# A change to a kernel

A Trainium2 kernel in raw Bass for eight cores. Each change is traced through the code before it is run; then its result is given, and at the end why.

## The inputs

From the reference program:

~~~python
kernel_name = 'mk_seq_postln_d4_jaxref_r8_f7c715'
~~~

The reference program's inputs, by name, type and shape, before any split over the cores:

~~~text
L0_attn_x: float32 [4, 512, 128]
L0_attn_W_in: float32 [128, 512]
L0_attn_b_in: float32 [512]
L0_attn_conv_w: float32 [256, 1, 4]
L0_attn_conv_b: float32 [256]
L0_attn_A: float32 [256, 16]
L0_attn_C: float32 [256, 16]
L0_attn_Dp: float32 [256]
L0_attn_W_out: float32 [256, 128]
L0_attn_b_out: float32 [128]
L0_ffn_router_w: float32 [128, 8]
L0_ffn_router_bias: float32 []
L0_ffn_gate_w: float32 [8, 128, 64]
L0_ffn_up_w: float32 [8, 128, 64]
L0_ffn_down_w: float32 [8, 64, 128]
L0_ffn_s_gate_w: float32 [128, 256]
L0_ffn_s_up_w: float32 [128, 256]
L0_ffn_s_down_w: float32 [256, 128]
L1_attn_w_in: float32 [128, 128]
L1_attn_w_out: float32 [128, 128]
L1_attn_w_gate: float32 [128, 128]
L1_attn_b_gate: float32 [128]
L1_attn_log_decay: float32 [64]
L1_attn_frequency: float32 [64]
L1_attn_coupling: float32 [4, 16, 16]
L1_attn_w_mlp1: float32 [512, 128]
L1_attn_b_mlp1: float32 [512]
L1_attn_w_mlp2: float32 [128, 512]
L1_attn_b_mlp2: float32 [128]
L1_attn_ln1_g: float32 [128]
L1_attn_ln1_b: float32 [128]
L1_attn_ln2_g: float32 [128]
L1_attn_ln2_b: float32 [128]
L1_ffn_W_fc: float32 [512, 128]
L1_ffn_ln_w: float32 [512]
L1_ffn_ln_b: float32 [512]
L1_ffn_W_proj: float32 [128, 512]
L2_attn_wq: float32 [1024, 128]
L2_attn_bq: float32 [1024]
L2_attn_wk: float32 [1024, 128]
L2_attn_bk: float32 [1024]
L2_attn_wv: float32 [1024, 128]
L2_attn_bv: float32 [1024]
L2_attn_wo: float32 [128, 1024]
L2_attn_bo: float32 [128]
L2_ffn_W1: float32 [128, 512]
L2_ffn_b1: float32 [512]
L2_ffn_W2: float32 [512, 128]
L2_ffn_b2: float32 [128]
L3_attn_Wq: float32 [128, 128]
L3_attn_bq: float32 [128]
L3_attn_Wk: float32 [128, 128]
L3_attn_bk: float32 [128]
L3_attn_Wv: float32 [128, 128]
L3_attn_bv: float32 [128]
L3_attn_Wo: float32 [128, 128]
L3_attn_bo: float32 [128]
L3_attn_Wfc: float32 [128, 128]
L3_attn_bfc: float32 [128]
L3_attn_proj: float32 [16, 8]
L3_ffn_Wqkv: float32 [6, 128, 3072]
L3_ffn_q_scale: float32 [6, 64]
L3_ffn_k_scale: float32 [6, 64]
L3_ffn_Wo: float32 [6, 1024, 128]
L3_ffn_ln_g: float32 [6, 128]
L3_ffn_ln_b: float32 [6, 128]
L3_ffn_W1: float32 [6, 128, 682]
L3_ffn_b1: float32 [6, 682]
L3_ffn_W2: float32 [6, 341, 128]
L3_ffn_b2: float32 [6, 128]
~~~

## The kernel

This version passes the check below. Parts that the changes do not touch are left out, as marked.

~~~python
from contextlib import ExitStack, contextmanager
from functools import partial
import numpy as np
import concourse.bass as bass
from concourse import mybir
F32 = mybir.dt.float32
BF16 = mybir.dt.bfloat16
I32 = mybir.dt.int32
ALU = mybir.AluOpType
ACT = mybir.ActivationFunctionType
AX_X = mybir.AxisListType.X
ds = bass.ds
P = 128
CORES, BATCHES = 8, 4
SHARED = CORES // BATCHES
B, L, D = 1, 512, 128
# ... lines 17 to 42 stand in the diff
        self.r = sb("norm_sum", [P, NT, D])
        self.stats = sb("norm_stats", [P, NT, 6])
        self.moments = sb("norm_moments", [P, NT, 2])
        self.veps = sb("norm_veps", [P, NT])
        self.rstd = sb("norm_rstd", [P, NT])
WARM_START, WARM_MIX, WARM_CHECK, WARM_EXPERTS, WARM_NORM, WARM_GATE, WARM_LAYERS = 9, 2, 4, 16, 8, 18, 12
# ... lines 49 to 57 left out
def pool_rstd(e, s, nb, half, eps=LN_EPS, round_=0):
    for i, (first, end) in enumerate(ROOTS):
        tiles, n = slice(first, end), len(ROOTS) * round_ + i + 1
        e.wait_ge(s["moments_ready"], NT * round_ + end)
        e.tensor_scalar(nb.veps[:, tiles], nb.moments[:, tiles, 1], eps, None, ALU.add).then_inc(s["eps_added"], 1)
        e.wait_ge(s["eps_added"], n)
        e.tensor_tensor(nb.rstd[:, tiles], nb.veps[:, tiles], half.to_broadcast([P, end - first]), ALU.pow).then_inc(s["rstd_ready"], 1)
def vector_normalize(e, s, nb, value, out, round_=0, signal=None):
    for i, (first, end) in enumerate(ROOTS):
        e.wait_ge(s["rstd_ready"], len(ROOTS) * round_ + i + 1)
        for t in range(first, end):
# ... lines 69 to 71 left out
E0 = 256
NS = 16
TAPS = 4
SCAN_STEPS = 8
NEWTON_STEPS = 7
CHECKED = NEWTON_STEPS - 2
NEWTON_TOLERANCE = 4e-6
ROWS = 32
PARTS0 = P // ROWS
STEPS0 = L // PARTS0
EC = E0 // P
def recurrence_stage(nc, ps, x_dram, xT_dram, x_all, W, C, CE, half, nb, next_xT, zeros, eg, ternary, ident_bf, mask_bf):
    with ExitStack() as ctx:
        sbl = lambda n, shape, dtype=F32: ctx.enter_context(nc.sbuf_tensor(n, shape, dtype))
        xT = sbl("r_xT", [P, TAPS - 1 + L])
        mixed = sbl("r_mixed", [P, EC, TAPS, ROWS])
        mix = sbl("r_mix", [P, TAPS * ROWS])
        tap_bias = sbl("r_tap_bias", [P, EC, TAPS])
        bias = sbl("r_bias", [P, EC, TAPS - 1 + STEPS0])
        taps = sbl("r_taps", [P, EC, TAPS])
        skip_bias = sbl("r_skip_bias", [P, EC])
        diagonal = sbl("r_diagonal", [P, EC, TAPS, P])
        down = sbl("r_down", [P, P])
        u_first = sbl("r_u_first", [P, 1])
        xp = sbl("r_xp", [P, EC, TAPS - 1 + L])
        sig = sbl("r_sig", [P, EC, L])
        y = sbl("r_y", [P, EC, L])
        xb = sbl("r_x_biased", [P, NT, D])
        h = sbl("r_h", [P, 1 + STEPS0])
        arg, fun, square, slope, residual, step, spare = (
            sbl(f"r_newton_{n}", [P, STEPS0]) for n in ("arg", "fun", "square", "slope", "residual", "step", "spare"))
        norm2, small = sbl("r_newton_norm2", [P, 1]), sbl("r_newton_small", [P, 1])
        rows_small = sbl("r_newton_rows_small", [1, 1], I32)
        powers = PowerBuffers(sbl)
        u = ps[5][:, 0:STEPS0]
        starts, rows_small_psum = ps[0][:, 0:1], ps[0][0:1, 256:257]
# ... lines 108 to 126 stand in the diff
                e.wait_ge(s["w_rest"], 16)
                e.wait_ge(s["early_loaded"], 16)
            @block.tensor
# ... lines 130 to 142 stand in the diff
                    if k == 0:
                        e.wait_ge(s["down_ready"], 1)
                        e.wait_ge(s["h_ready"], 1)
                    else:
                        e.wait_ge(s["step_ready"], k)
                    end = h[:, STEPS0:] if k == 0 else step[:, STEPS0 - 1:]
                    e.matmul(starts, down[:], end, start=(k == 0), stop=True, skip_group_check=True).then_inc(s["start_ready"], 1)
                e.wait_ge(s["zeros_ready"], 1)
                keep_warm(e, zeros, ps[7], WARM_START)
                e.wait_ge(s["w_loaded"], 16)
                e.wait_ge(s["mixed_ready"], 1)
                for c in range(EC):
                    mm = e.matmul(ps[6][:, 0:TAPS * ROWS], W["L0_W_in_turned"][:, c * P:(c + 1) * P],
                                  mixed[:, c].rearrange("p k n -> p (k n)"), start=(c == 0), stop=(c == EC - 1))
                mm.then_inc(s["mix_psum"], 1)
                keep_warm(e, zeros, ps[7], WARM_MIX)
                e.wait_ge(s["x_pad_zero"], 1)
                e.wait_ge(s["xT_loaded"], 16)
                e.wait_ge(s["mix_ready"], 1)
                for j in range(PARTS0):
                    for k in range(TAPS):
                        e.matmul(u[ROWS * j:ROWS * (j + 1)], mix[:, ROWS * k:ROWS * (k + 1)], xT[:, STEPS0 * j + k:STEPS0 * (j + 1) + k],
                                 start=(k == 0), stop=False, skip_group_check=True)
                e.wait_ge(s["bias_ready"], 1)
                for j in range(PARTS0):
                    first = 0 if j == 0 else TAPS - 1
                    for c in range(EC):
                        mm = e.matmul(u[ROWS * j:ROWS * (j + 1)], W["L0_A"][:, ROWS * c:ROWS * (c + 1)], bias[:, c, first:first + STEPS0],
# ... lines 171 to 191 stand in the diff
                    for j in range(PARTS0):
                        mm = e.matmul(y_psum(c, j), W["L0_CT"][ROWS * j:ROWS * (j + 1), c * P:(c + 1) * P], h[ROWS * j:ROWS * (j + 1), 1:],
                                      start=False, stop=True, skip_group_check=True)
                        if c == EC - 1:
                            mm.then_inc(s["ch_psum"], 1)
                for t in range(NT):
                    e.wait_ge(s["y_ready"], EC * (t + 1))
                    for c in range(EC):
                        mm = e.matmul(out[t], y[:, c, t * P:(t + 1) * P], W["L0_W_out"][:, c * P:(c + 1) * P], start=(c == 0),
                                      stop=(c == EC - 1))
# ... lines 202 to 207 left out
            def _(e):
                e.memset(zeros[:], 0.0).then_inc(s["zeros_ready"], 1)
                e.memset(xT[:, 0:TAPS - 1], 0.0).then_inc(s["x_pad_zero"], 1)
                e.memset(xp[:, :, 0:TAPS - 1], 0.0).then_inc(s["xp_pad_zero"], 1)
                e.memset(h[:, 0:1], 0.0).then_inc(s["h_zero"], 1)
                e.wait_ge(s["w_loaded"], 16)
                all_taps = [P, EC, TAPS, ROWS]
# ... lines 215 to 223 stand in the diff
                e.tensor_copy(u_first[:], u[:, 0:1]).then_inc(s["u_copied"], 1)
                e.wait_ge(s["u_copied"], 1)
                for k in range(NEWTON_STEPS):
                    e.wait_ge(s["start_ready"], k + 1)
                    e.tensor_tensor(arg[:, 0:1], u_first[:], starts, ALU.add).then_inc(s["arg_ready"], 1)
                    if k:
# ... lines 230 to 247 stand in the diff
                e.wait_ge(s["step_ready"], NEWTON_STEPS)
                e.tensor_tensor(h[:, 1:], h[:, 1:], step[:], ALU.add).then_inc(s["h_ready"], 1)
                e.wait_ge(s["skip_bias_ready"], 1)
                e.wait_ge(s["sig_ready"], EC)
                for j in range(PARTS0):
                    e.wait_ge(s["ch_psum"], j + 1)
                    for c in range(EC):
                        part = slice(STEPS0 * j, STEPS0 * (j + 1))
# ... lines 256 to 261 left out
            def _(e):
                def biased(c):
                    e.wait_ge(s["xp_psum"], c + 1)
                    e.activation(xp[:, c, TAPS - 1:], ps[3 + c][:], ACT.Identity, bias=W["L0_b_in"][:, c:c + 1]).then_inc(s["xp_ready"], 1)
                def opened(c):
                    e.wait_ge(s["z_psum"], c + 1)
                    e.activation(sig[:, c], ps[6 + c][:], ACT.Sigmoid, bias=W["L0_b_in"][:, EC + c:EC + c + 1]).then_inc(s["sig_ready"], 1)
                e.preload_act_table_set("sigmoid_and_others")
                e.wait_ge(s["w_loaded"], 16)
                e.activation(powers.mag[:], W["L1_log_decay"], ACT.Sigmoid).then_inc(s["mag_ready"], 1)
                e.preload_act_table_set("trig_and_small")
                e.wait_ge(s["mix_psum"], 1)
                e.activation(mix[:], ps[6][:, 0:TAPS * ROWS], ACT.Copy).then_inc(s["mix_ready"], 1)
                scalar_sines(e, s, powers)
                e.wait_ge(s["h_zero"], 1)
# ... lines 277 to 282 stand in the diff
                    e.activation(square[:], fun[:], ACT.Square).then_inc(s["square_ready"], 1)
                    if k < EC:
                        biased(k)
                    elif k < 2 * EC:
                        opened(k - EC)
# ... lines 288 to 295 stand in the diff
                    e.wait_ge(s["h_ready"], NEWTON_STEPS + 1)
                    for j in range(PARTS0):
                        if j:
                            e.dma_start(h[ROWS:, 0:1], h[0:P - ROWS, STEPS0:]).then_inc(s["part_moved"], 16)
                            e.wait_ge(s["part_moved"], 16 * j)
                        with e.Fori(0, STEPS0 // SCAN_STEPS) as i:
# ... lines 302 to 307 left out
                            e.sem_clear(s["h_step"])
                e.sem_inc(s["scan_done"], 1)
                e.wait_ge(s["w_rest"], 16)
                for i in range(2):
                    if i:
                        e.wait_ge(s["parts_ready"], i)
# ... lines 314 to 319 stand in the diff
                then = counted(e, s["bias_step"])
                e.memset(down[:, 0:ROWS], 0.0).then_inc(s["down_zero"], 1)
                e.wait_ge(s["w_loaded"], 16)
                by_tap = lambda name: W[name].rearrange("p (c k) -> p c k", k=TAPS)
                per_tap = lambda column: column.unsqueeze(2).to_broadcast([P, EC, TAPS])
                then(e.tensor_tensor(tap_bias[:], by_tap("L0_conv_w"), per_tap(W["L0_b_in"][:, 0:EC]), ALU.mult))
                then(e.tensor_tensor(bias[:, :, 0], W["L0_conv_b"], tap_bias[:, :, TAPS - 1], ALU.add))
                for k in range(1, TAPS):
                    then(e.tensor_tensor(bias[:, :, k], bias[:, :, k - 1], tap_bias[:, :, TAPS - 1 - k], ALU.add))
                e.tensor_copy(bias[:, :, TAPS:], bias[:, :, TAPS - 1:TAPS].to_broadcast([P, EC, STEPS0 - 1])).then_inc(s["bias_ready"], 1)
                e.wait_ge(s["c_loaded"], 16)
                e.wait_ge(s["down_zero"], 1)
                e.tensor_copy(down[:, ROWS:], C["ident"][:, 0:P - ROWS]).then_inc(s["down_ready"], 1)
                e.tensor_tensor(taps[:], by_tap("L0_conv_w"), per_tap(W["L0_Dp"]), ALU.mult).then_inc(s["taps_ready"], 1)
                e.tensor_tensor(skip_bias[:], W["L0_conv_b"], W["L0_Dp"], ALU.mult).then_inc(s["skip_bias_ready"], 1)
                e.wait_ge(s["taps_ready"], 1)
                square_taps = [P, TAPS, P]
                for c in range(EC):
                    e.tensor_tensor(diagonal[:, c], C["ident"].unsqueeze(1).to_broadcast(square_taps),
# ... lines 339 to 344 stand in the diff
                e.tensor_copy(mask_bf[:], CE["causal_mask"]).then_inc(s["masks_ready"], 1)
                pool_rstd(e, s, nb, half)
KS = 64
CH = 64
NCH = L // CH
# ... lines 350 to 353 left out
POWER_SIGNALS = " phase_step mag_ready rest_ready sines_ready hold_ready power_step joined_psum joined_ready"
class Eigen:
    def __init__(self, sb):
        self.cos = sb("eig_cos", [P, CH])
        self.sin = sb("eig_sin", [P, CH])
        self.minus_sin = sb("eig_minus_sin", [P, CH])
        self.decay = sb("eig_decay", [P, NCH, CH])
        self.joined = sb("eig_joined", [P, D])
class PowerBuffers:
    def __init__(self, sb):
        self.phase, self.turns, self.rest, self.half, self.sq, self.sin, self.hold = (
            sb(f"pow_{k}", [P, CH]) for k in ("phase", "turns", "rest", "half", "sq", "sin", "hold"))
        self.mag = sb("pow_mag", [P, 1])
def counted(e, semaphore):
    n = [0]
    def then(i):
        n[0] += 1
# ... lines 371 to 379 stand in the diff
    then(e.scalar_tensor_tensor(b.rest[:], b.turns[:], -TWO_PI_2, b.rest[:], ALU.mult, ALU.add))
    then(e.scalar_tensor_tensor(b.rest[:], b.turns[:], -TWO_PI_3, b.rest[:], ALU.mult, ALU.add))
    e.tensor_scalar(b.rest[:], b.rest[:], 3.1415925, -3.1415925, ALU.min, ALU.max).then_inc(s["rest_ready"], 1)
def scalar_sines(e, s, b):
    e.wait_ge(s["rest_ready"], 1)
# ... lines 385 to 396 stand in the diff
    if step == 1:
# ... lines 398 to 404 stand in the diff
def tensor_join(e, s, W, joined):
    e.matmul(joined, W["L1_coupling"], W["L1_w_out"], start=True, stop=True).then_inc(s["joined_psum"], 1)
def scalar_joined(e, s, eg, joined):
    e.wait_ge(s["joined_psum"], 1)
    e.activation(eg.joined[:], joined, ACT.Copy).then_inc(s["joined_ready"], 1)
# ... lines 410 to 413 left out
class TernaryBuffers:
    def __init__(self, sb):
        self.part, self.total, self.gamma, self.rgamma = (sb(f"ter_{k}", [P, 2]) for k in ("part", "total", "gamma", "rgamma"))
        self.absolute, self.above, self.below = (sb(f"ter_{k}", [P, HID3]) for k in ("absolute", "above", "below"))
# ... lines 418 to 422 left out
def scalar_total(e, s, b, total):
    e.wait_ge(s["total_psum"], 1)
    e.activation(b.total[:], total, ACT.Copy).then_inc(s["total_ready"], 1)
# ... lines 426 to 430 left out
def pool_ternary(e, s, W, b):
    then = counted(e, s["ternary_step"])
    for i, name in enumerate(TERNARY):
        w = W[name]
        then(e.tensor_scalar(b.above[:], w, b.rgamma[:, i:i + 1], 0.5, ALU.mult, ALU.is_gt))
# ... lines 436 to 439 left out
def tensor_turn(e, src, bank, ident, signal, ready=None, before=0):
# ... lines 441 to 443 left out
        mm = e.transpose(bank[:, t * P:(t + 1) * P], src(t), ident)
# ... lines 445 to 447 left out
def keep_warm(e, zeros, bank, products):
    for _ in range(products):
        e.matmul(bank[:], zeros[:, 0:P], zeros[:], start=True, stop=True)
# ... lines 451 to 455 left out
        mm = e.transpose(banks[t // (NT - 1)][:, t * P:(t + 1) * P], x_all[:, t], ident)
# ... lines 457 to 463 left out
def vector_finish(e, s, nb, y, x, x_all, relu=False, round_=0, signal=None):
    for step in range(NT + 2):
        if step < NT:
            e.wait_ge(s["out_psum"], step + 1)
# ... lines 468 to 481 left out
NE, TOPK = 8, 4
# ... lines 483 to 487 left out
def experts_stage(nc, ps, x_all, W, C, half, nb, xT, zeros, ternary, W_later, ident_bf):
    with ExitStack() as ctx:
# ... lines 490 to 512 left out
        with stage(nc, "moe", names) as (block, s):
# ... lines 514 to 518 left out
            def _(e):
                e.dma_start(W_later.all[:], W_later.dram).then_inc(s["later_loaded"], 16)
                e.wait_ge(s["later_loaded"], 16)
            @block.tensor
            def _(e):
# ... lines 524 to 559 left out
                    spread(n)
                    down(n - 2)
                down(CHUNKS - 2)
                down(CHUNKS - 1)
# ... lines 564 to 570 stand in the diff
                e.wait_ge(s["gate_psum"], 1)
                for c in range(CHUNKS):
                    if c >= 2:
                        e.wait_ge(s["up_read"], c - 1)
# ... lines 575 to 577 left out
            def _(e):
# ... lines 579 to 602 left out
                first = bc(C["comes_first"].rearrange("p (i j) -> p i j", j=NE).unsqueeze(1), s4)
# ... lines 604 to 636 left out
def eigen_stage(nc, ps, x_all, W, C, half, nb, xT, zeros, eg):
    with ExitStack() as ctx:
# ... lines 639 to 641 left out
        gate = sbl("eig_gate", [P, NT, D])
# ... lines 643 to 652 left out
        with stage(nc, "eig", names) as (block, s):
# ... lines 654 to 691 left out
            def _(e):
                e.preload_act_table_set("sigmoid_and_others")
                for r in range(2):
# ... lines 695 to 697 left out
                    if r == 0:
                        e.wait_ge(s["gate_psum"], 1)
                        e.activation(gate[:].rearrange("p t d -> p (t d)"), ps[3][:], ACT.Sigmoid).then_inc(s["gate_ready"], 1)
# ... lines 701 to 706 left out
            def _(e):
# ... lines 708 to 711 left out
                e.tensor_tensor(z[:], chunked(ps[1][:]), bc(eg.cos[:]), ALU.mult).then_inc(s["turned_in"], 1)
                e.wait_ge(s["beta_psum"], 2)
                e.tensor_tensor(z2[:], chunked(ps[2][:]), bc(eg.minus_sin[:]), ALU.mult).then_inc(s["turned_in"], 1)
# ... lines 715 to 721 left out
                e.tensor_tensor(z[:], dd[:], bc(eg.cos[:]), ALU.mult).then_inc(s["c_half"], 1)
                e.wait_ge(s["c_half"], 1)
                first = z[:, 1:, 0]
                e.tensor_tensor(first, chunked(ps[1][:])[:, 0:NCH - 1, CH - 1], first, ALU.add).then_inc(s["c_ready"], 1)
                e.wait_ge(s["swap2_psum"], 1)
                e.tensor_tensor(z2[:], chunked(ps[6][:]), bc(eg.sin[:]), ALU.mult).then_inc(s["c_ready"], 1)
# ... lines 728 to 732 left out
                e.tensor_tensor(x1[:], gate[:], x_all[:], ALU.add).then_inc(s["x1_ready"], 1)
# ... lines 734 to 828 left out
def causal_stage(nc, ps, x_all, W, C, half, nb, xT, zeros, banks, ident_bf, mask_bf, prefetch):
# ... lines 830 to 835 left out
    for engine in ("scalar", "vector", "gpsimd"):
# ... lines 837 to 847 left out
    with ExitStack() as ctx:
# ... lines 849 to 859 left out
        with stage(nc, "att", names) as (block, s):
# ... lines 861 to 922 left out
            def _(e):
                for quad in range(QUADS4):
# ... lines 925 to 933 left out
                    if quad == 0:
                        for to, dram in prefetch:
                            e.dma_start(to, dram).then_inc(s["prefetched"], 16)
# ... lines 937 to 940 left out
            def _(e):
# ... lines 942 to 975 left out
                def values(w):
                    quad, qt = divmod(w, NT)
                    steps = steps_of_values(w)
# ... lines 979 to 996 left out
                def project(t, pairs):
                    for c in pairs:
                        e.wait_ge(s["o_read"], 2 * (c // 2) + t // 2 + 1)
                        mm = e.matmul(Y(t), oT[:, c, t * P:(t + 1) * P], W["L2_wo"][:, c * P:(c + 1) * P], start=(c == 0),
                                      stop=(c == PAIRS4 - 1), skip_group_check=True)
                    if c == PAIRS4 - 1:
                        mm.then_inc(s["out_psum"], 1)
# ... lines 1004 to 1018 left out
            def _(e):
                def exponentials(u):
                    p, i = divmod(u, 2)
                    e.wait_ge(s["bias_ready"], p + 1)
# ... lines 1023 to 1029 left out
                for what, n in work_of4("scalar"):
                    if what == "rope":
                        if n == 0:
                            for which in range(2):
                                for odd in range(2):
                                    e.wait_ge(s[f"added_{'qk'[which]}"], odd + 1)
                                    for j in by_act(0, which, odd):
                                        e.activation(head_half(0, which, odd, j), rotated_half(which, odd, j), ACT.Copy).then_inc(s["rope_copied"], 1)
# ... lines 1038 to 1041 left out
            def _(e):
# ... lines 1043 to 1061 left out
                def maxima(p):
# ... lines 1063 to 1068 left out
                    e.tensor_scalar(nmx[:, places(p)], mx[:, places(p)], -SCALE4, None, ALU.mult).then_inc(s["bias_ready"], 1)
# ... lines 1070 to 1100 left out
def relu_stage(nc, ps, x_all, W, C, half, nb, xT, zeros):
    HC = HID5 // P
    with ExitStack() as ctx:
# ... lines 1104 to 1107 left out
        with stage(nc, "mlp", names) as (block, s):
            @block.tensor
            def _(e):
# ... lines 1111 to 1113 left out
                for c, t in contraction_order(HC):
                    if t == 0:
                        e.wait_ge(s["h_ready"], c + 1)
# ... lines 1117 to 1122 left out
            def _(e):
                for c in range(HC):
                    e.wait_ge(s["h_psum"], c + 1)
                    e.activation(hT[:, c], ps[1 + c][:], ACT.Relu, bias=W["L2f_b1"][:, c:c + 1]).then_inc(s["h_ready"], 1)
# ... lines 1127 to 1140 left out
def features_stage(nc, ps, x_all, W, C, half, nb, xT, zeros, second, x_win, x_in):
    HF = FEATS // P
    with ExitStack() as ctx:
# ... lines 1144 to 1162 left out
        with stage(nc, "rf", names) as (block, s):
# ... lines 1164 to 1232 left out
            def _(e):
# ... lines 1234 to 1237 left out
                e.activation(v1[:, :, 0:D], ps[3][:].rearrange("p (t d) -> p t d", d=D), ACT.Copy).then_inc(s["v_ready"], 1)
# ... lines 1239 to 1243 left out
                for m in range(HF):
                    e.wait_ge(s["fT_psum"], m + 1)
                    e.activation(fT[:, m], ps[4 + m][:], ACT.Copy).then_inc(s["fT_ready"], 1)
                e.wait_ge(s["oT_psum"], 1)
                e.activation(oT[:], ps[0][:], ACT.Copy).then_inc(s["oT_ready"], 1)
# ... lines 1249 to 1329 left out
WIN = 32
# ... lines 1331 to 1353 left out
class LayerBuffers:
    def __init__(self, nc, ctx, first_weights):
        sbl = lambda n, shape, dtype=F32: ctx.enter_context(nc.sbuf_tensor(n, shape, dtype))
        self.weights = [first_weights] + [sbl(f"lay_weights{i}", [P, LAYER_WIDTH]) for i in range(1, WEIGHT_BUFFERS)]
        self.at, o = {}, 0
        for n, w in LAYER_COLUMNS:
            self.at[n] = slice(o, o + w)
            o += w
        self.ident = sbl("lay_ident", [P, P], BF16)
        self.zeros = sbl("lay_zeros", [P, WARM_COLUMNS], BF16)
        self.mask = sbl("lay_mask", [P, 2, GP * KEYS7], BF16)
        self.table = sbl("lay_table", [P, 2, 4, WT, DK7])
        self.xT = sbl("lay_xT", [P, 1 + LW])
        self.raw = sbl("lay_raw", [P, RAW_BUFFERS, 2 * INNER7])
        self.sq = sbl("lay_sq", [P, 2 * INNER7])
        self.part = sbl("lay_turned", [P, 2 * INNER7])
        self.qk = sbl("lay_qk", [P, 2 * INNER7])
        self.v = sbl("lay_v", [P, 2, INNER7])
        self.blocks = sbl("lay_v_blocks", [P, BLOCK_BUFFERS, WINDOWS, PAIRS7 * DK7])
        self.oT = sbl("lay_oT", [P, 2, PAIRS7, P])
        self.qT = sbl("lay_qT", [P, PAIRS7, 2, P])
        self.kT = sbl("lay_kT", [P, PAIRS7, WIN + LW])
        self.ss = sbl("lay_squares", [P, QK_BUFFERS, 2 * H7])
        self.norm2 = sbl("lay_norm2", [P, QK_BUFFERS, 2 * H7])
        self.ln = sbl("lay_log", [P, 2 * H7])
        self.seed = sbl("lay_seed", [P, 2 * H7])
        self.step = sbl("lay_step", [P, 2, 2 * H7])
        self.rn = sbl("lay_rnorm", [P, QK_BUFFERS, 2 * H7])
        self.mx = sbl("lay_max", [P, 4, 2, GP])
        self.sm = sbl("lay_sum", [P, 4, GP, 2])
        self.rs = sbl("lay_rsum", [P, 4, GP, 2])
        self.scores = sbl("lay_scores", [P, 2, GP, 2, KEYS7])
        self.prob = sbl("lay_prob", [P, 2, GP, 2, KEYS7])
        self.probT = sbl("lay_probT", [P, 2, GP, P])
        self.o = sbl("lay_o", [P, 2, GP, 2, DK7])
        self.xg = sbl("lay_x_mlp", [P, 2, D])
        self.xgb = sbl("lay_x_mlp_biased", [P, 2, D])
        self.xs = sbl("lay_x_shifted", [P, D])
        self.xgT = sbl("lay_x_mlpT", [P, P])
        self.hid = sbl("lay_hidden", [P, HC7, P])
        self.stats = sbl("lay_stats", [P, 6])
        self.moments = sbl("lay_moments", [P, 2])
        self.veps = sbl("lay_veps", [P, 1])
        self.rstd = sbl("lay_rstd", [P, 1])
# ... lines 1398 to 1419 left out
def work_of(engine):
    for n in range(-2, TILES + 3):
        for item in ORDER[engine]:
# ... lines 1423 to 1426 left out
            else:
                what, d = item.split()
                if 0 <= n + int(d) < TILES:
                    half = what[-1] if what[-1] in "01" else ""
                    yield what.removesuffix(half), int(half or 0), n + int(d)
def layers_stage(nc, ps, banks, x_win, x_in, C, late, half, lb, layers_dram, nb, out):
# ... lines 1433 to 1448 left out
    W = lambda n, name: lb.w(layer_of(n), name)
    loads_of = lambda layer: (layer + layer % 2) // 2
    OWN, NEXT = 16 * (2 * WINDOWS - 1) * 2, 16 * 2
    with stage(nc, "lay", names) as (block, s):
        S = lambda u, odd: ps[2 + 2 * (u % 2) + odd]
# ... lines 1454 to 1518 left out
        def turned(e, what, n):
# ... lines 1520 to 1525 left out
            for hf in range(2):
                to, of = slice(32 * hf, 32 * hf + 32), slice(32 - 32 * hf, 64 - 32 * hf)
                sin = lb.table[:, layer_of(n) % 2, 1 if what == "q" else 3, at(n), to].unsqueeze(1).to_broadcast([P, H7, DK7 // 2])
                e.tensor_tensor(part[:, :, to], src[:, :, of], sin, ALU.mult).then_inc(s[f"turned_ready_{what}"], 1)
# ... lines 1530 to 1563 left out
        def _(e):
# ... lines 1565 to 1571 left out
            def fill(slot):
# ... lines 1573 to 1576 left out
                if what == "x":
                    if n >= WT:
                        wait_read(e, ("mlp", 0, n - WT))
# ... lines 1580 to 1630 left out
            def scores(u):
# ... lines 1632 to 1643 left out
                for j in range(GP):
                    for w in range(WINDOWS):
                        queries = slice(WIN * w, WIN * (w + 1))
                        first = at(n) * P + WIN * w
# ... lines 1648 to 1685 left out
        def _(e):
            def take(slot):
# ... lines 1688 to 1692 left out
                elif what == "x":
                    e.activation(lb.xT[0:HALF, at(n) * P:(at(n) + 1) * P], src[0:HALF, 0:P], ACT.Copy).then_inc(s["first_half_turned"], 1)
                    e.activation(lb.xT[HALF:, 1 + at(n) * P:1 + (at(n) + 1) * P], src[HALF:, 0:P], ACT.Copy).then_inc(read_signal(slot), 1)
                elif what in ("q", "k"):
# ... lines 1697 to 1702 left out
                    e.activation(lb.raw[:, n % RAW_BUFFERS, o:o + 512], src[:], ACT.Copy).then_inc(read_signal(slot), 1)
                elif what == "mlpT":
                    e.activation(lb.xgT[:], src[:, 0:P], ACT.Identity, bias=W(n, "ln")[:, 1:2], scale=W(n, "ln")[:, 0:1]).then_inc(read_signal(slot), 1)
            def gelu(n):
# ... lines 1707 to 1709 left out
                if n >= 1:
                    wait_full(e, ("mlp", 0, n - 1))
# ... lines 1712 to 1722 left out
            def seed(n):
                e.wait_ge(s["norm2_ready_k"], n + 1)
                e.wait_ge(s["norm2_ready_q"], n + 1)
                e.activation(lb.ln[:], lb.norm2[:, n % QK_BUFFERS], ACT.Ln).then_inc(s["log_ready"], 1)
# ... lines 1727 to 1730 left out
            def load(layer, early):
                cols = slice(0, EARLY_WIDTH) if early else slice(EARLY_WIDTH, LAYER_WIDTH)
                e.dma_start(lb.weights[layer % 2][:, cols], layers_dram[layer][:, cols]).then_inc(s[f"{'early' if early else 'later'}{layer % 2}"], 16)
            def weights(n):
                layer = layer_of(n)
                if layer >= 1 and layer + 1 < DEPTH:
                    wait_read(e, ("mlp", 0, n - WT))
# ... lines 1738 to 1761 left out
        def _(e):
# ... lines 1763 to 1768 left out
            def newton(n):
                k = n % QK_BUFFERS
                e.wait_ge(s["seed_ready"], n + 1)
                e.scalar_tensor_tensor(lb.step[:, 0], lb.seed[:], -0.5, lb.norm2[:, k], ALU.mult, ALU.mult).then_inc(s["step0_ready"], 1)
                e.wait_ge(s["step0_ready"], n + 1)
                e.tensor_tensor(lb.step[:, 1], lb.step[:, 0], lb.seed[:], ALU.mult).then_inc(s["step1_ready"], 1)
                e.wait_ge(s["step1_ready"], n + 1)
                e.scalar_tensor_tensor(lb.rn[:, k], lb.step[:, 1], 1.5, lb.seed[:], ALU.add, ALU.mult).then_inc(s["rnorm_ready"], 1)
# ... lines 1777 to 1788 left out
            def take(slot):
# ... lines 1790 to 1802 left out
                elif what == "value":
                    wait_read(e, ("gate", 0, n))
# ... lines 1805 to 1868 left out
        def _(e):
# ... lines 1870 to 1875 left out
            def rstd(n):
# ... lines 1877 to 1879 left out
                e.tensor_tensor(lb.rstd[:], lb.veps[:], half, ALU.pow).then_inc(s["rstd_ready"], 1)
            def bias(n):
                e.wait_ge(s["xg_ready"], n + 1)
                if n >= 2:
                    wait_read(e, ("mlp", 0, n - 2))
# ... lines 1885 to 1894 left out
            for t in range(WT):
# ... lines 1896 to 1898 left out
                e.tensor_tensor(nb.rstd[:, t:t + 1], nb.veps[:, t:t + 1], half, ALU.pow).then_inc(s["whole_rstd"], 1)
class Packed:
    def __init__(self, nc, ctx, name, layout, dram, first=()):
        self.width = sum(w for _, w in layout)
        self.all = ctx.enter_context(nc.sbuf_tensor(name + "_sb", [P, self.width], F32))
        self.dram = dram
        self.at = {}
        self.ends = []
        o = 0
        for n, w in layout:
            self.at[n] = (o, w)
            o += w
            if n in first:
                self.ends.append(o)
    def __getitem__(self, name):
        o, w = self.at[name]
        return self.all[:, o:o + w]
class Names:
    def __init__(self, *packs):
        self.packs = packs
    def __getitem__(self, name):
        return next(p for p in self.packs if name in p.at)[name]
def build(nc, a, layouts):
    with ExitStack() as ctx:
        def sb(name, shape, dtype=F32):
            return ctx.enter_context(nc.sbuf_tensor(name, shape, dtype))
        banks = ctx.enter_context(nc.psum_tensor("banks", [P, BANKS, BANK], F32))
        ps = [banks[:, i] for i in range(BANKS)]
        x_all = sb("x_all", [P, B * NT, D])
        C = Packed(nc, ctx, "constants", layouts["constants"], a["constants"])
        nb = NormBuffers(sb)
        half = C["minus_half"]
        xT = sb("x_batchT", [P, L])
        second = sb("second_window", [P, 1], mybir.dt.int32)
        x_win, x_in = sb("x_window", [P, WT, D]), sb("x_in", [P, WT, D])
        late = Packed(nc, ctx, "late", layouts["late"], a["late"])
        first_weights = sb("lay_weights0", [P, LAYER_WIDTH])
        with ExitStack() as early:
            sbe = lambda n, shape, dtype=F32: early.enter_context(nc.sbuf_tensor(n, shape, dtype))
            W_later = Packed(nc, early, "weights_later", layouts["weights_later"], a["weights_later"])
            CE = Packed(nc, early, "early", layouts["early"], a["early"])
            CC = Names(C, CE)
            zeros = sbe("zeros", [P, BANK], BF16)
# ... lines 1942 to 1948 stand in the diff
                experts_stage(*args, ternary, W_later, ident_bf)
                eigen_stage(*args, eg)
                ternary_stage(*args)
            args = (nc, ps, x_all, W_later, CC, half, nb, xT, zeros)
            prefetch = [(late.all[:], late.dram), (first_weights[:], a["layers"][0]), (second[:], a["second"])]
# ... lines 1954 to 1956 left out
        layers_stage(nc, ps, banks, x_win, x_in, C, late, half, LayerBuffers(nc, ctx, first_weights), a["layers"], nb, a["out"])
def host_layouts(v, window):
    def rows(w):
        w = np.asarray(w)
        k, m = w.shape
        return w.reshape(k // P, P, m).transpose(1, 0, 2).reshape(P, -1)
    def cols(b):
        return np.asarray(b).reshape(-1, P).T
    def row(b):
        b = np.asarray(b).reshape(1, -1)
        return np.repeat(b, P, 0)
    z = np.zeros
    weights = []
    add = lambda n, w: weights.append((n, np.ascontiguousarray(w, dtype=np.float32)))
    A = np.asarray(v["L0_attn_A"])
    A_pad = z((E0, ROWS), np.float32)
    A_pad[:, :NS] = A
    CT = z((PARTS0, ROWS, E0), np.float32)
    CT[:, :NS] = np.asarray(v["L0_attn_C"]).T
    add("L0_W_in_turned", rows(np.asarray(v["L0_attn_W_in"])[:, :E0].T))
    add("L0_b_in", cols(v["L0_attn_b_in"]))
    cw = np.asarray(v["L0_attn_conv_w"]).reshape(E0 // P, P, TAPS).transpose(1, 0, 2).reshape(P, -1)
    add("L0_conv_w", cw)
    add("L0_conv_b", cols(v["L0_attn_conv_b"]))
    add("L0_A", rows(A_pad))
# ... lines 1982 to 1987 stand in the diff
    add("L0_W_out", rows(v["L0_attn_W_out"]))
    add("L0_b_out", row(v["L0_attn_b_out"]))
    add("moe_router", np.asarray(v["L0_ffn_router_w"]))
    pairs = lambda w: np.asarray(w).transpose(1, 0, 2).reshape(D, NE * IE)
# ... lines 1992 to 1994 left out
    add("moe_down", rows(np.concatenate([np.asarray(v["L0_ffn_down_w"]).reshape(NE * IE, D), np.asarray(v["L0_ffn_s_down_w"])], 0)))
# ... lines 1996 to 2000 left out
    add("L1_w_in_swapped", np.concatenate([w_in[KS:], w_in[:KS]]).T)
# ... lines 2002 to 2015 left out
    first_weights, weights = weights, []
# ... lines 2017 to 2023 left out
    two_pairs = np.asarray(v["L2_attn_wo"]).T.reshape(QUADS4, 2, 2, DK4, D)
    add("L2_wo", rows(two_pairs.transpose(0, 2, 1, 3, 4).reshape(H4 * DK4, D)))
# ... lines 2026 to 2039 left out
    add("L3_proj", proj)
    constants = []
    addc = lambda n, w: constants.append((n, np.ascontiguousarray(w, dtype=np.float32)))
# ... lines 2043 to 2051 stand in the diff
    for part in range(PARTS):
        for i in range(NE):
            spread[part * NE + i, IE * i:IE * (i + 1)] = 1
    adde("pair_of_expert", spread)
    adde("comes_first", np.repeat((np.arange(NE)[None] < np.arange(NE)[:, None]).reshape(1, -1), P, 0))
    adde("swap", np.roll(np.eye(P), KS, 0))
    f32 = np.float32
    i, j = np.arange(P)[:, None], np.arange(P)[None]
    adde("causal_mask", np.where(j > i, MASKED, 0.0))
    theta = f32(10000.0) ** (np.arange(0, DK4, 2, dtype=f32) / f32(DK4))
    freqs = np.arange(L, dtype=f32)[:, None] * (f32(1) / theta)[None]
    emb = np.concatenate([freqs, freqs], 1).T
    sign = np.where(np.arange(DK4) % 2 == 0, -1.0, 1.0)[:, None]
    for odd, name in enumerate(("even", "odd")):
        adde(f"rope4_cos_{name}", np.tile(np.cos(emb)[odd::2], (4, 1)))
        adde(f"rope4_sin_{name}", np.tile((np.sin(emb) * sign)[odd::2], (4, 1)))
    adde("head_of_feature", np.arange(P)[:, None] // DH6 == np.arange(H6)[None])
    own = np.zeros((P, FEATS // P, D + H6))
    for m in range(FEATS // P):
        h = (m * P + np.arange(P)) // M6
        own[:, m, :D] = h[:, None] == np.arange(D)[None] // DH6
        own[:, m, D:] = h[:, None] == np.arange(H6)[None]
    adde("own_columns", own.reshape(P, -1))
    late = []
    addl = lambda n, w: late.append((n, np.ascontiguousarray(w, dtype=np.float32)))
    back = np.arange(P)[:, None] % WIN - (np.arange(KEYS7)[None] - WIN)
    band = np.where((back >= 0) & (back <= WIN), 0.0, MASKED)
    first = np.where((np.arange(P)[:, None] < WIN) & (np.arange(KEYS7)[None] < WIN), MASKED, band)
    addl("band_masks", np.concatenate([np.tile(first, (1, GP)), np.tile(band, (1, GP))], 1))
# ... lines 2081 to 2116 left out
def kernel(**v):
# ... lines 2118 to 2121 left out
    lay = laid[0][1]
    x = np.asarray(v["L0_attn_x"])
    in_maps = []
    for core in range(CORES):
# ... lines 2126 to 2133 left out
    for batch in range(BATCHES):
        first, second = (results[SHARED * batch + part]["out"] for part in range(SHARED))
# ... lines 2136 to 2138 left out
~~~

## The check

Each version is built for the chip and then run in the instruction-level simulator with its race detector on. The run must end, and the outputs must be finite and agree with the reference within bounds. A version can fail by a data race, a semaphore race, a deadlock, NaN or inf, wrong values, a read of memory that it has not written, or a refusal by the build. The simulator fills memory that was never written with NaN and refuses most reads of bytes that still belong to an earlier tile.

## Change 1, to the kernel above

~~~diff
--- before.py
+++ after.py
@@ -17,26 +17,34 @@
 NT = L // P
 LN_EPS = 1e-5
 BANKS, BANK = 8, 512
-FIRST_SEMAPHORE = 110
+FIRST_SEMAPHORES, END_SEMAPHORES = (110, 182), 256
 MASKED = -1e30
 LARGEST = 3e38
 class Signals:
-    def __init__(self, nc, ctx, stage, names):
+    def __init__(self, nc, ctx, stage, names, first, end):
         self.nums = []
         self.of = {}
         for i, n in enumerate(names.split()):
-            s = ctx.enter_context(nc.semaphore(f"{stage}_{n}", num=FIRST_SEMAPHORE + i))
+            assert first + i < end
+            s = ctx.enter_context(nc.semaphore(f"{stage}_{n}", num=first + i))
             self.nums.append(s.num)
             self.of[n] = s
     def __getitem__(self, name):
         return self.of[name]
+STAGES = ("rec", "moe", "eig", "tern", "att", "mlp", "rf", "lay")
 @contextmanager
 def stage(nc, name, signals):
+    turn = STAGES.index(name) % 2
+    first, end = FIRST_SEMAPHORES[turn], (*FIRST_SEMAPHORES, END_SEMAPHORES)[turn + 1]
     with ExitStack() as ctx:
-        s = Signals(nc, ctx, name, signals)
+        s = Signals(nc, ctx, name, signals, first, end)
         with nc.Block(no_gpsimd_drain=True) as block:
             yield block, s
-        nc.all_engine_barrier(sems_to_clear=range(min(s.nums), max(s.nums) + 1))
+        used = range(min(s.nums), max(s.nums) + 1)
+        if name == STAGES[-1]:
+            nc.all_engine_barrier(sems_to_clear=used)
+        else:
+            nc.gpsimd.sem_clear(used)
 NORM_SIGNALS = " sum_ready stats_ready moments_ready eps_added rstd_ready"
 class NormBuffers:
     def __init__(self, sb):
@@ -108,19 +116,20 @@
         out = [ps[i][:, 0:P] for i in (6, 7, 0, 5)]
         joined, total = ps[3][:, 256:256 + D], ps[4][:, 256:258]
         y_psum = lambda c, j: ps[1 + j][:, STEPS0 * c:STEPS0 * (c + 1)]
-        end_second = W.ends[1]
+        end_first, end_projection, end_second = W.ends
         names = ("zeros_ready x_pad_zero xp_pad_zero h_zero x_loaded xT_loaded w_loaded w_second w_rest early_loaded c_loaded "
-                 "mixed_ready mix_psum mix_ready bias_step bias_ready taps_ready diagonal_ready down_zero down_ready u_ready u_copied "
+                 "w_projection mixed_ready mix_psum mix_ready bias_step bias_ready taps_ready diagonal_ready down_zero down_ready u_ready u_copied "
                  "xp_psum xp_ready z_psum sig_ready start_ready h_ready arg_ready fun_ready square_ready slope_ready residual_ready "
                  "step_ready norm2_ready small_ready rows_small_psum rows_small_ready scan_done h_step part_moved ch_psum skip_bias_ready "
                  "xb_ready y_ready out_psum masks_ready" + POWER_SIGNALS + TERNARY_SIGNALS + NORM_SIGNALS + NEXT_SIGNALS)
         with stage(nc, "rec", names) as (block, s):
             @block.sync
             def _(e):
-                e.dma_start(W.all[:, 0:W.ends[0]], W.dram[:, 0:W.ends[0]]).then_inc(s["w_loaded"], 16)
+                e.dma_start(W.all[:, 0:end_first], W.dram[:, 0:end_first]).then_inc(s["w_loaded"], 16)
                 e.dma_start(xT[:, TAPS - 1:], xT_dram).then_inc(s["xT_loaded"], 16)
                 e.dma_start(C.all[:], C.dram).then_inc(s["c_loaded"], 16)
-                e.dma_start(W.all[:, W.ends[0]:end_second], W.dram[:, W.ends[0]:end_second]).then_inc(s["w_second"], 16)
+                e.dma_start(W.all[:, end_first:end_projection], W.dram[:, end_first:end_projection]).then_inc(s["w_projection"], 16)
+                e.dma_start(W.all[:, end_projection:end_second], W.dram[:, end_projection:end_second]).then_inc(s["w_second"], 16)
                 e.dma_start(x_all[:], x_dram.rearrange("(j p) d -> p j d", p=P)).then_inc(s["x_loaded"], 16)
                 e.dma_start(W.all[:, end_second:], W.dram[:, end_second:]).then_inc(s["w_rest"], 16)
                 e.dma_start(CE.all[:], CE.dram).then_inc(s["early_loaded"], 16)
@@ -130,13 +139,18 @@
             def _(e):
                 def project(c):
                     e.matmul(ps[3 + c][:], W["L0_W_in"][:, c * P:(c + 1) * P], xT[:, TAPS - 1:], start=True, stop=True).then_inc(s["xp_psum"], 1)
-                def gate(c):
-                    e.matmul(ps[6 + c][:], W["L0_W_in"][:, E0 + c * P:E0 + (c + 1) * P], xT[:, TAPS - 1:], start=True,
-                             stop=True).then_inc(s["z_psum"], 1)
-                def convolve(c, j):
-                    e.wait_ge(s["xp_ready"], EC)
-                    e.wait_ge(s["diagonal_ready"], c + 1)
-                    for k in range(TAPS):
+                def gate(c, i):
+                    half = slice(L // 2 * i, L // 2 * (i + 1))
+                    mm = e.matmul(ps[6 + c][:, half], W["L0_W_in"][:, E0 + c * P:E0 + (c + 1) * P], xT[:, TAPS - 1:][:, half],
+                                  start=True, stop=True)
+                    if i == 1:
+                        mm.then_inc(s["z_psum"], 1)
+                def convolve(first, end):
+                    for n in range(first, end):
+                        c, j, k = n // (PARTS0 * TAPS), n // TAPS % PARTS0, n % TAPS
+                        if j == 0 and k == 0:
+                            e.wait_ge(s["xp_ready"], c + 1)
+                            e.wait_ge(s["diagonal_ready"], c + 1)
                         e.matmul(y_psum(c, j), diagonal[:, c, k], xp[:, c, STEPS0 * j + k:STEPS0 * (j + 1) + k],
                                  start=(k == 0 and c == 0), stop=False, skip_group_check=True)
                 def bring_down(k):
@@ -171,21 +185,29 @@
                                       start=False, stop=(c == EC - 1), skip_group_check=True)
                 mm.then_inc(s["u_ready"], 1)
                 bring_down(0)
-                e.wait_ge(s["w_second"], 16)
-                for c in range(EC):
-                    project(c)
+                e.wait_ge(s["w_projection"], 16)
+                project(0)
+                project(1)
                 bring_down(1)
-                for c in range(EC):
-                    gate(c)
+                gate(0, 0)
+                gate(0, 1)
+                gate(1, 0)
                 bring_down(2)
+                gate(1, 1)
                 e.wait_ge(s["xp_pad_zero"], 1)
-                for i in range(2 * EC):
-                    for j in range(PARTS0 // 2):
-                        convolve(i // 2, PARTS0 // 2 * (i % 2) + j)
-                    bring_down(3 + i)
+                convolve(0, 5)
+                bring_down(3)
+                convolve(5, 12)
+                bring_down(4)
+                convolve(12, 19)
+                bring_down(5)
+                convolve(19, 26)
+                bring_down(6)
                 e.wait_ge(s["small_ready"], 1)
                 e.matmul(rows_small_psum, small[:], C["ones"][:, 0:1], start=True, stop=True).then_inc(s["rows_small_psum"], 1)
+                convolve(26, 32)
                 keep_warm(e, zeros, ps[7], WARM_CHECK)
+                e.wait_ge(s["w_second"], 16)
                 e.wait_ge(s["h_ready"], NEWTON_STEPS + 1)
                 e.wait_ge(s["scan_done"], 1)
                 for c in range(EC):
@@ -215,9 +237,8 @@
                 e.tensor_tensor(mixed[:], W["L0_A"].rearrange("p (c n) -> p c n", n=ROWS).unsqueeze(2).to_broadcast(all_taps),
                                 W["L0_conv_w"].rearrange("p (c k) -> p c k", k=TAPS).unsqueeze(3).to_broadcast(all_taps),
                                 ALU.mult).then_inc(s["mixed_ready"], 1)
-                e.wait_ge(s["c_loaded"], 16)
-                vector_phases(e, s, W, C, powers)
-                vector_decay(e, s, C, powers, eg)
+                vector_phases(e, s, W, powers)
+                vector_decay(e, s, W, powers, eg)
                 e.wait_ge(s["u_ready"], 1)
                 e.wait_ge(s["h_ready"], 1)
                 e.tensor_tensor(arg[:, 1:], u[:, 1:], h[:, 1:STEPS0], ALU.add).then_inc(s["arg_ready"], 1)
@@ -230,18 +251,18 @@
                         e.wait_ge(s["step_ready"], k)
                         e.tensor_tensor(h[:, 1:], h[:, 1:], step[:], ALU.add).then_inc(s["h_ready"], 1)
                     if k < 4:
-                        vector_power(e, s, C, powers, eg, k)
+                        vector_power(e, s, W, powers, eg, k)
                     e.wait_ge(s["fun_ready"], k + 1)
                     e.wait_ge(s["h_ready"], k + 1)
                     e.tensor_tensor(residual[:], fun[:], h[:, 1:], ALU.subtract).then_inc(s["residual_ready"], 1)
-                    if k == CHECKED + 1:
-                        e.wait_ge(s["norm2_ready"], 1)
-                        e.tensor_scalar(small[:], norm2[:], 1.0, None, ALU.is_le).then_inc(s["small_ready"], 1)
                     e.wait_ge(s["square_ready"], k + 1)
                     e.tensor_scalar(slope[:], square[:], -1.0, 1.0, ALU.mult, ALU.add).then_inc(s["slope_ready"], 1)
                     e.wait_ge(s["residual_ready"], k + 1)
                     e.wait_ge(s["slope_ready"], k + 1)
                     e.tensor_tensor_scan(step[:], slope[:], residual[:], 0.0, ALU.mult, ALU.add).then_inc(s["step_ready"], 1)
+                    if k == CHECKED:
+                        e.wait_ge(s["norm2_ready"], 1)
+                        e.tensor_scalar(small[:], norm2[:], 1.0, None, ALU.is_le).then_inc(s["small_ready"], 1)
                     if k < NEWTON_STEPS - 1:
                         e.wait_ge(s["step_ready"], k + 1)
                         e.tensor_tensor(arg[:, 1:], arg[:, 1:], step[:, 0:STEPS0 - 1], ALU.add).then_inc(s["arg_ready"], 1)
@@ -277,6 +298,9 @@
                 e.wait_ge(s["u_ready"], 1)
                 e.activation(h[:, 1:], u, ACT.Tanh).then_inc(s["h_ready"], 1)
                 for k in range(NEWTON_STEPS):
+                    if k == CHECKED + 1:
+                        e.wait_ge(s["rows_small_psum"], 1)
+                        e.activation(rows_small[:], rows_small_psum, ACT.Copy).then_inc(s["rows_small_ready"], 1)
                     e.wait_ge(s["arg_ready"], 2 * (k + 1))
                     e.activation(fun[:], arg[:], ACT.Tanh).then_inc(s["fun_ready"], 1)
                     e.wait_ge(s["fun_ready"], k + 1)
@@ -288,8 +312,6 @@
                     elif k == CHECKED:
                         e.wait_ge(s["residual_ready"], CHECKED + 1)
                         e.activation(spare[:], residual[:], ACT.Square, scale=1.0 / NEWTON_TOLERANCE, accum_out=norm2[:]).then_inc(s["norm2_ready"], 1)
-                e.wait_ge(s["rows_small_psum"], 1)
-                e.activation(rows_small[:], rows_small_psum, ACT.Copy).then_inc(s["rows_small_ready"], 1)
                 e.wait_ge(s["rows_small_ready"], 1)
                 converged = e.value_load(rows_small[0:1, 0:1], min_val=0, max_val=P)
                 with e.If(converged != P):
@@ -314,6 +336,7 @@
                     scalar_absolute(e, s, W, ternary, i)
                 scalar_joined(e, s, eg, joined)
                 scalar_total(e, s, ternary, total)
+                e.preload_act_table_set("exp_and_others")
                 scalar_copy_next(e, s, next_xT, (ps[1], ps[2]))
             @block.gpsimd
             def _(e):
@@ -339,6 +362,7 @@
                                     taps[:, c].unsqueeze(2).to_broadcast(square_taps), ALU.mult).then_inc(s["diagonal_ready"], 1)
                 e.wait_ge(s["w_second"], 16)
                 e.wait_ge(s["x_loaded"], 16)
+                e.wait_ge(s["h_ready"], NEWTON_STEPS + 1)
                 e.tensor_tensor(xb[:], x_all[:], W["L0_b_out"].unsqueeze(1).to_broadcast([P, NT, D]), ALU.add).then_inc(s["xb_ready"], 1)
                 e.wait_ge(s["early_loaded"], 16)
                 e.tensor_copy(ident_bf[:], C["ident"]).then_inc(s["masks_ready"], 1)
@@ -371,9 +395,9 @@
         i.then_inc(semaphore, 1)
         e.wait_ge(semaphore, n[0])
     return then
-def vector_phases(e, s, W, C, b):
+def vector_phases(e, s, W, b):
     then = counted(e, s["phase_step"])
-    then(e.tensor_scalar(b.phase[:], C["steps"], W["L1_frequency"], None, ALU.mult))
+    then(e.tensor_scalar(b.phase[:], W["powers_steps"], W["L1_frequency"], None, ALU.mult))
     then(e.tensor_scalar(b.turns[:], b.phase[:], 1 / (2 * np.pi), ROUND, ALU.mult, ALU.add))
     then(e.tensor_scalar(b.turns[:], b.turns[:], -ROUND, None, ALU.add))
     then(e.scalar_tensor_tensor(b.rest[:], b.turns[:], -TWO_PI_1, b.phase[:], ALU.mult, ALU.add))
@@ -385,12 +409,12 @@
     e.activation(b.sin[:], b.rest[:], ACT.Sin).then_inc(s["sines_ready"], 1)
     e.activation(b.half[:], b.rest[:], ACT.Sin, scale=0.5).then_inc(s["sines_ready"], 1)
     e.preload_act_table_set("sigmoid_and_others")
-def vector_decay(e, s, C, b, eg):
+def vector_decay(e, s, W, b, eg):
     e.wait_ge(s["mag_ready"], 1)
-    e.tensor_scalar(b.hold[:], C["not_first"], b.mag[:], None, ALU.mult).then_inc(s["hold_ready"], 1)
+    e.tensor_scalar(b.hold[:], W["powers_not_first"], b.mag[:], None, ALU.mult).then_inc(s["hold_ready"], 1)
     e.wait_ge(s["hold_ready"], 1)
     e.tensor_copy(eg.decay[:], b.hold[:].unsqueeze(1).to_broadcast([P, NCH, CH]))
-def vector_power(e, s, C, b, eg, step):
+def vector_power(e, s, W, b, eg, step):
     if step == 0:
         e.wait_ge(s["sines_ready"], 2)
         e.tensor_tensor(b.sq[:], b.half[:], b.half[:], ALU.mult).then_inc(s["power_step"], 1)
@@ -398,7 +422,7 @@
         e.wait_ge(s["power_step"], 1)
         e.tensor_scalar(eg.cos[:], b.sq[:], -2.0, 1.0, ALU.mult, ALU.add)
     if step == 2:
-        e.tensor_scalar(eg.sin[:], b.sin[:], C["half_sign"], None, ALU.mult).then_inc(s["power_step"], 1)
+        e.tensor_scalar(eg.sin[:], b.sin[:], W["powers_half_sign"], None, ALU.mult).then_inc(s["power_step"], 1)
     if step == 3:
         e.wait_ge(s["power_step"], 2)
         e.tensor_scalar(eg.minus_sin[:], eg.sin[:], -1.0, None, ALU.mult)
@@ -564,7 +588,6 @@
                 keep_warm(e, zeros, ps[5], WARM_EXPERTS)
             @block.scalar
             def _(e):
-                e.preload_act_table_set("exp_and_others")
                 e.wait_ge(s["shifted"], 1)
                 e.activation(ex[:], lg[:], ACT.Exp).then_inc(s["exp_ready"], 1)
                 e.preload_act_table_set("silu_and_others")
@@ -1942,7 +1965,7 @@
             ident_bf, mask_bf = sbe("ident_bf", [P, P], BF16), sbe("mask_bf", [P, P], BF16)
             with ExitStack() as first:
                 sbf = lambda n, shape, dtype=F32: first.enter_context(nc.sbuf_tensor(n, shape, dtype))
-                W = Packed(nc, first, "weights", layouts["weights"], a["weights"], first=("L1_frequency", "L0_b_out"))
+                W = Packed(nc, first, "weights", layouts["weights"], a["weights"], first=("L1_frequency", "L0_W_in", "L0_b_out"))
                 eg, ternary = Eigen(sbf), TernaryBuffers(sbf)
                 recurrence_stage(nc, ps, a["L0_attn_x"], a["L0_attn_xT"], x_all, W, C, CE, half, nb, xT, zeros, eg, ternary, ident_bf, mask_bf)
                 args = (nc, ps, x_all, W, CC, half, nb, xT, zeros)
@@ -1982,6 +2005,9 @@
     add("L0_Dp", cols(v["L0_attn_Dp"]))
     twice = lambda c: np.concatenate([np.asarray(c)] * 2).reshape(P, 1)
     add("L1_log_decay", twice(v["L1_attn_log_decay"]))
+    add("powers_steps", np.repeat(np.arange(CH).reshape(1, -1), P, 0))
+    add("powers_not_first", np.repeat((np.arange(CH) > 0).reshape(1, -1), P, 0))
+    add("powers_half_sign", np.where(np.arange(P) < KS, 1.0, -1.0).reshape(P, 1))
     add("L1_frequency", twice(v["L1_attn_frequency"]))
     add("L0_W_in", np.asarray(v["L0_attn_W_in"]))
     add("L0_CT", CT.reshape(P, E0))
@@ -2043,9 +2069,6 @@
     addc("ident", np.eye(P))
     addc("ones", np.ones((P, P)))
     addc("minus_half", np.full((P, 1), -0.5))
-    addc("steps", np.repeat(np.arange(CH).reshape(1, -1), P, 0))
-    addc("not_first", np.repeat((np.arange(CH) > 0).reshape(1, -1), P, 0))
-    addc("half_sign", np.where(np.arange(P) < KS, 1.0, -1.0).reshape(P, 1))
     early = []
     adde = lambda n, w: early.append((n, np.ascontiguousarray(w, dtype=np.float32)))
     spread = np.zeros((P, PAIRS * P))
~~~

### Trace

1. Hunks in order.
- Semaphore plan: `FIRST_SEMAPHORES, END_SEMAPHORES = (110, 182), 256`. Stages alternate ranges, and the closing `all_engine_barrier` becomes `nc.gpsimd.sem_clear(used)` except after `lay`.
- Recurrence loads: new `w_projection`; weights are loaded in four parts.
- PE: `gate` is split into halves, `convolve` runs over a flat n in 0..31, and `xp_ready` is waited per c. The newton interleave is rearranged; `w_second` is waited later.
- DVE: the `c_loaded` wait goes; power helpers read `W["powers_*"]`; `small` moves from k = CHECKED+1 to the end of k = CHECKED.
- ACT: the copy of `rows_small_psum` moves to the head of k = CHECKED+1; `exp_and_others` is preloaded in `rec`.
- Pool: `xb` waits `h_ready` >= 8.
- Host: three columns move from constants to weights; `first=` names three ends.

2. Semaphore ranges. `rec`, `eig`, `att`, `rf` take 110..181 (72); the others take 182..255 (74). The printed `rec` names are 48, with 8 power and 5 norm names, making 61; 11 remain for the ternary and next-stage names, whose strings are left out. The names of `att` and `lay` are left out too, so the assert cannot be counted. Could the clear meet a late wait? It follows the exit of `nc.Block`; what that exit emits is not printed. Reuse of a range comes two stages later, after another block exit, so an ordered exit suffices. Nothing printed shows a failure.

3. Loads. `ends` is filled in layout order: `L1_frequency`, `L0_W_in`, `L0_b_out`; three values unpack into three names. `powers_steps`, `powers_not_first` and `powers_half_sign` are added before `L1_frequency`, hence inside `w_loaded`, which DVE waits on before `vector_phases`. `project` and `gate` read `L0_W_in` after `w_projection` >= 16. `L0_CT` and `L0_W_out` are read after `e.wait_ge(s["w_second"], 16)`. The move adds 64+64+1 columns to W and takes the same 129 from C, so the total does not grow.

4. Does removing DVE's `c_loaded` wait expose PE's `C["ones"]` read, which had an order through `small_ready`? PE waits `down_ready` in `bring_down(0)`, and Pool produces that after `e.wait_ge(s["c_loaded"], 16)`. That read remains ordered.

5. `gate`. `gate(0,0)` and `gate(0,1)` each write half of bank 6 with `start=True`; the second clears only written-bits, and nothing accumulates there. `z_psum` counts once per c. `opened(0)` at k = 2 waits 1, issued after `bring_down(1)`; `opened(1)` at k = 3 waits 2, issued after `bring_down(2)`. PE needs only `step_ready` >= 2 to get there, so no cycle forms.

6. `convolve`, run by hand. n = 0: c = 0, j = 0, bank 1, waits `xp_ready` >= 1. n = 8..11: j = 2, bank 3, which `biased(0)` read. n = 12..15: j = 3, bank 4, which `biased(1)` reads, while only `xp_ready` >= 1 has been waited. Is that bank free? `convolve(12, 19)` follows `bring_down(4)`, which waits `step_ready` >= 4. Step k = 3 waits `square_ready` >= 4, and ACT ran `biased(1)` at k = 1, earlier in its strict FIFO queue. The chain holds. n = 16 then waits `xp_ready` >= 2, and n = 31 is the last. Start flags fall only on c = 0, k = 0, once per bank, so c = 1 overwrites at cleared bits and then adds.

7. Newton check, deadlock. At k = 5 DVE writes `residual` (count 6), then slope and step (`step_ready` 6), then waits `norm2_ready`. ACT at k = 5 waits `residual_ready` >= 6, already given, and signals. DVE writes `small`. PE does `bring_down(6)` on `step_ready` >= 6, then waits `small_ready`, then the check matmul. ACT at k = 6 waits `rows_small_psum`. No cycle.

8. Which bank does the check use? `starts, rows_small_psum = ps[0][:, 0:1], ps[0][0:1, 256:257]`: both are bank 0, and partition 0 is in both. Before the change, `small` was made at k = 6 after the residual, hence after DVE's k = 6 read of `starts`. The PE write to bank 0 was therefore ordered behind that read. Is it still?

9. Now `small` is issued at the end of k = 5. DVE order from there: `small` (small_ready 1); `wait_ge(s["step_ready"], 6)`; `arg[:, 1:]` update; k = 6: `wait_ge(s["start_ready"], 7)`; `e.tensor_tensor(arg[:, 0:1], u_first[:], starts, ALU.add)`, a bank 0 read over all partitions.
PE order: matmul into `starts` (start_ready 7), `wait_ge(s["small_ready"], 1)`, matmul into `rows_small_psum`, a bank 0 write. After `small`, PE needs nothing further from DVE, and DVE's read needs only `start_ready` 7, which precedes the check matmul. No semaphore orders the write and the read either way. The columns differ (0 against 256), but the Trainium skill's PSUM page says that two engines in the same bank and quadrant collide whatever the addresses, and that the hardware does not arbitrate.

10. The same place on ACT: `e.activation(rows_small[:], rows_small_psum, ACT.Copy)` now comes before `wait_ge(s["arg_ready"], 14)`, so ACT's bank 0 read is also unordered with DVE's read of `starts`. By the same PSUM page, read against read collides as well. Earlier iterations are safe: `bring_down(k)` waits `step_ready` k, which follows DVE's read of the previous `starts`.

11. Remaining places. `convolve(26, 32)` writes banks 2 to 4, away from bank 0. Pool's `h_ready` >= 8 is reached: 1 from Tanh, 6 in the loop, 1 at the end, none depending on `xb`. The table preload precedes the next stage's Exp; the printed Copy activation is a filler function in every set.

12. Weighing. The block exit and unseen name counts cannot be settled from the printed lines. The bank 0 pair of step 9 is unordered on every schedule, with the ACT/DVE pair beside it. Values would probably still be finite and right in a simulator, so the forecast is a reported PSUM bank conflict between PE's check matmul (or ACT's copy) and DVE's read of `starts` at k = 6. What remains is the chance that the detector looks at bytes alone.

Verdict before the run: it fails with a data race (chance of passing: 25 in 100).

### Result

The version failed with a data race.

~~~text
PsumBankConflict: PSUM bank conflict (core 0): DVE READ(banks) and the earlier PE WRITE(banks) both use PSUM bank 0, partitions 0-31, and nothing orders them: the earlier instruction is PE instruction #77 and engine DVE is only synchronized with PE instructions through #76.
Prior Instruction I-162 :  PE Matmult wait:S[rec_small_ready]>=1 out=[dt.float32@banks_set+256:[[4096, 1], [1, 1]]] in=[dt.float32@constants_sb_set+128:[[257, 128], [1, 1]], dt.float32@r_newton_small_set:[[1, 128], [1, 1]]] start_tensor_calc=True stop_tensor_calc=True tile_size=(128, 32) tile_position=(0, 0)  update:S[rec_rows_small_psum]++1
Current Instruction I-341 : DVE TensorTensor wait:S[rec_start_ready]>=7 out=[dt.float32@r_newton_arg_set:[[128, 128], [1, 1]]] in=[dt.float32@r_u_first_set:[[1, 128], [1, 1]], dt.float32@banks_set:[[4096, 128], [1, 1]]] op=AluOpType.add  update:S[rec_arg_ready]++1
~~~

## Trying a fix

Steps 9 and 10 found this: I-162 is the check matmul writing `banks+256`, I-341 the k = 6 read of `starts`. This repair orders both bank 0 accesses behind that read. Its increment is `arg_ready` 14, so one PE wait also orders ACT's copy through `rows_small_psum`.

~~~diff
--- before.py
+++ after.py
@@ -205,4 +205,5 @@
                 bring_down(6)
                 e.wait_ge(s["small_ready"], 1)
+                e.wait_ge(s["arg_ready"], 2 * NEWTON_STEPS)
                 e.matmul(rows_small_psum, small[:], C["ones"][:, 0:1], start=True, stop=True).then_inc(s["rows_small_psum"], 1)
                 convolve(26, 32)
~~~

DVE raises `arg_ready` twice per Newton step, and the fourteenth increment belongs to the reported read. That read needs only `start_ready` 7, which PE gives earlier, so no cycle forms. ACT's copy waits for the matmul and is ordered too. No increment follows the fourteenth. The remaining risk is a second fault in the bare `sem_clear` between stages or in left-out semaphore names, which the first message could have hidden; that lowers the chance somewhat. Chance of passing: 83 in 100.

The patched version passed the check.

The pass confirms that PE's wait for `arg_ready` 14 orders both bank 0 accesses; it was not run on a chip. The patch cures the fault. It gives up the overlap of the check matmul with DVE's `arg` updates, and ACT's copy, ahead of its k = 6 Tanh, waits behind it. "DVE raises `arg_ready` twice per Newton step" is false at k = 6, which raises it once; the fourteen are 1 before the loop, 7 reads and 6 updates.

## Why change 1 failed

The deciding rule is that two engines touching one bank and 32-partition quadrant need an order, whatever columns they use. It comes from the Trainium skill's PSUM page, and the run enforced it. Before the change, `small` was written at `k == CHECKED + 1`, behind DVE's read of `starts`, and the wait for it protected both bank 0 accesses.

On a chip, by that page, an overlap raises `PSUM_COLLISION` and can corrupt the read; not run.

The trace in hindsight. The forecast was right, and by the reported pair. Step 9 decided it: `small_ready` frees PE before DVE's k = 6 read of `starts`.

Step 11 is false in "`convolve(26, 32)` writes banks 2 to 4": n = 26 and 27 give j = 2 and n = 28 to 31 give j = 3, so only banks 3 and 4 are written. The conclusion about bank 0 stands. Step 1's "three columns move" is false as a count: three named arrays move, of 129 columns together, as step 3 has it.

Step 10's second fault, ACT's copy against DVE's read in bank 0, is not named by the message; by the code it is real, and the patched version lacks it, as the copy there waits for a matmul that follows the read.

Step 2 rested on left-out name strings and block exit; the patched version keeps that plan, so the check accepts it. Step 12's doubt about a byte-only detector is settled by the message.

To carry over. When a producer is moved earlier in a loop, list which accesses its old place kept behind it, and compare PSUM operands by bank and 32-partition quadrant, for every engine that touches them, not by column.
